# A change to a kernel

A Trainium2 kernel in Tile for eight cores. Each change is traced through the code before it is run; then its result is given, and at the end why.

## The inputs

From the reference program:

~~~python
kernel_name = 'mk_adaln_d1_jaxref_r8_c24b73'
~~~

The reference program's inputs, by name, type and shape, before any split over the cores:

~~~text
L0_attn_x: bfloat16 [4, 512, 256]
L0_attn_wq: bfloat16 [256, 256]
L0_attn_wk: bfloat16 [256, 256]
L0_attn_wv: bfloat16 [256, 256]
L0_attn_wo: bfloat16 [256, 256]
L0_ffn_gate_w: bfloat16 [32, 256]
L0_ffn_gate_up_proj: bfloat16 [32, 192, 256]
L0_ffn_down_proj: bfloat16 [32, 256, 96]
L0_ffn_shared_gate_w: bfloat16 [512, 256]
L0_ffn_shared_up_w: bfloat16 [512, 256]
L0_ffn_shared_down_w: bfloat16 [256, 512]
L0_ffn_shared_expert_gate_w: bfloat16 [1, 256]
L0_c: bfloat16 [4, 256]
L0_wmod: bfloat16 [256, 1536]
~~~

## The kernel

This version passes the check below.

~~~python
import concourse.bass as bass
import concourse.tile as tile
from concourse import mybir
from concourse.masks import make_identity
AF = mybir.ActivationFunctionType
ALU = mybir.AluOpType
AX = mybir.AxisListType
ET = mybir.EngineType
BF = mybir.dt.bfloat16
F32 = mybir.dt.float32
I32 = mybir.dt.int32
HEADROOM = 80.0
MAX_SPREAD = 148.0
FLAG_BITS = 0x3F7D70A4
EARLY = 3
GROUPS = [list(range(8))]
SIDES = ("left", "right")
def input_shard_spec():
    allc = ("core_a", "core_b", "hbm")
    return {
        "L0_attn_x": (("core_a", "core_b"), None, None),
        "L0_c": (("core_a", "core_b"), None),
        "L0_ffn_gate_up_proj": (allc, None, None),
        "L0_ffn_down_proj": (allc, None, None),
        "L0_ffn_shared_gate_w": (allc, None),
        "L0_ffn_shared_up_w": (allc, None),
        "L0_ffn_shared_down_w": (None, allc),
    }
def kernel(tc, ins, outs):
    nc = tc.nc
    x = ins["L0_attn_x"]
    wq, wk, wv, wo = (ins["L0_attn_w" + s] for s in "qkvo")
    gw = ins["L0_ffn_gate_w"]
    gu = ins["L0_ffn_gate_up_proj"]
    dn = ins["L0_ffn_down_proj"]
    sgw, suw, sdw = ins["L0_ffn_shared_gate_w"], ins["L0_ffn_shared_up_w"], ins["L0_ffn_shared_down_w"]
    segw = ins["L0_ffn_shared_expert_gate_w"]
    cin, wmod = ins["L0_c"], ins["L0_wmod"]
    out = outs[0]
    import contextlib
    with contextlib.ExitStack() as st:
        man = contextlib.ExitStack()
        man.enter_context(tc.manual_schedule(engines={ET.PE, ET.Activation, ET.DVE, ET.Pool}))
        cp = st.enter_context(tc.tile_pool(name="const", bufs=1))
        wp = st.enter_context(tc.tile_pool(name="work", bufs=2))
        pa = st.enter_context(tc.tile_pool(name="pacc", bufs=2, space=bass.MemoryType.PSUM))
        pt = st.enter_context(tc.tile_pool(name="ptp", bufs=2, space=bass.MemoryType.PSUM))
        pbx = [contextlib.ExitStack() for _ in range(2)]
        pbs = [pbx[i].enter_context(tc.tile_pool(name=f"pbig{i}", bufs=1, space=bass.MemoryType.PSUM, side=SIDES[i])) for i in range(2)]
        pms = [None, None]
        def to_moe(i):
            pbx[i].close()
            pms[i] = st.enter_context(tc.tile_pool(name=f"pmoe{i}", bufs=2, space=bass.MemoryType.PSUM, side=SIDES[i]))
        def big(i):
            return pbs[i % 2].tile([128, 1024], F32, name="big", tag="big")
        def acc():
            return pa.tile([128, 512], F32, name="acc", tag="acc")
        def tp(shape, dt):
            return pt.tile(shape, dt, name="tp", tag="tp")
        x_sb = cp.tile([128, 4, 256], BF, name="x_sb")
        xv = x[0].rearrange("(t p) d -> p t d", p=128)
        nc.sync.dma_start(out=x_sb[:, 0:2], in_=xv[:, 0:2])
        nc.scalar.dma_start(out=x_sb[:, 2:4], in_=xv[:, 2:4])
        w_sb = {nm: cp.tile([128, 2, 256], BF, name="w_sb_" + nm) for nm in "kqvo"}
        def wload(eng, nm, w):
            eng.dma_start(out=w_sb[nm][:], in_=w.rearrange("(b p) i -> p b i", p=128))
        cT = cp.tile([128, 2], BF, name="cT")
        nc.scalar.dma_start(out=cT[:], in_=cin[0].rearrange("(k p) -> p k", p=128))
        wload(nc.sync, "k", wk)
        wload(nc.scalar, "q", wq)
        wm = cp.tile([128, 2, 1536], BF, name="wm")
        wmv = wmod.rearrange("(k p) j -> p k j", p=128)
        gu_sb = cp.tile([128, 6, 256], BF, name="gu_sb")
        nc.sync.dma_start(out=wm[:, :, 0:512], in_=wmv[:, :, 0:512])
        nc.sync.dma_start(out=gu_sb[:], in_=gu.rearrange("e n d -> (e n) d").rearrange("(j p) d -> p j d", p=128))
        wload(nc.sync, "v", wv)
        dn_sb = cp.tile([128, 4, 2, 96], BF, name="dn_sb")
        nc.sync.dma_start(out=dn_sb[:].rearrange("p e b f -> p (e b) f"),
                          in_=dn.rearrange("e n d -> (e n) d").rearrange("(j p) d -> p j d", p=128))
        nc.sync.dma_start(out=wm[:, :, 512:1536], in_=wmv[:, :, 512:1536])
        sh_sb = cp.tile([128, 256], BF, name="sh_sb")
        nc.sync.dma_start(out=sh_sb[0:64], in_=sgw[:, :])
        nc.sync.dma_start(out=sh_sb[64:128], in_=suw[:, :])
        sd_sb = cp.tile([128, 2, 64], BF, name="sd_sb")
        nc.sync.dma_start(out=sd_sb[:], in_=sdw.rearrange("(b p) f -> p b f", p=128))
        gw_sb = cp.tile([33, 256], BF, name="gw_sb")
        nc.sync.dma_start(out=gw_sb[0:32], in_=gw[:, :])
        nc.sync.dma_start(out=gw_sb[32:33], in_=segw[:, :])
        wload(nc.sync, "o", wo)
        pid_sp = nc.sync.partition_id()
        own_sp = pid_sp % 2
        x_own = cp.tile([128, 2, 256], BF, name="x_own")
        nc.sync.dma_start(out=x_own[:], in_=x[0, bass.ds(own_sp * 256, 256), :].rearrange("(t p) d -> p t d", p=128))
        own_pe = nc.tensor.partition_id() % 2
        own_off = own_pe * 256
        wz = cp.tile([128, 512], BF, name="wz")
        ws = cp.tile([128, 1], F32, name="ws")
        wqT = cp.tile([128, 2, 16, 32], BF, name="wqT")
        wkT = cp.tile([128, 2, 16, 32], BF, name="wkT")
        identf = cp.tile([128, 128], F32, name="identf")
        ident = cp.tile([128, 128], BF, name="ident")
        mhalf = cp.tile([128, 4], F32, name="mhalf")
        ones16 = cp.tile([128, 1], F32, name="ones16")
        head = cp.tile([128, 1], F32, name="head")
        hmask = cp.tile([128, 4, 32], BF, name="hmask")
        bones = cp.tile([128, 80], F32, name="bones")
        bo4 = cp.tile([128, 4], F32, name="bo4")
        vaug = cp.tile([128, 4, 16, 17], BF, name="vaug")
        sel = cp.tile([128, 9, 128], BF, name="sel")
        modB = cp.tile([128, 6], F32, name="modB")
        gb = cp.tile([128, 256], F32, name="gb")
        gbr = cp.tile([128, 256], F32, name="gbr")
        gbm = cp.tile([128, 256], F32, name="gbm")
        gbn = cp.tile([128, 256], F32, name="gbn")
        screp = cp.tile([128, 2, 128], BF, name="screp")
        woT = cp.tile([128, 2, 256], BF, name="woT")
        gwf = cp.tile([128, 256], BF, name="gwf")
        cbs = [cp.tile([128, 128], BF, name=f"cb{t}") for t in range(2)]
        sdd = cp.tile([128, 2, 2, 64], BF, name="sdd")
        gwT = cp.tile([128, 2, 33], BF, name="gwT")
        gs_sb = cp.tile([128, 4, 4, 128], BF, name="gs_sb")
        ds_sb = cp.tile([128, 4, 256], BF, name="ds_sb")
        mv = cp.tile([128, 4, 2], F32, name="mv")
        h_tok = cp.tile([128, 4, 256], BF, name="h_tok")
        rstd = cp.tile([128, 4], F32, name="rstd")
        vcp, acp, gcp = nc.vector.tensor_copy, nc.scalar.copy, nc.gpsimd.tensor_copy
        def warm(n, cols=512):
            p = pt.tile([128, 512], F32, name="tp", tag="tp")
            for _ in range(n):
                nc.tensor.matmul(p[:, 0:cols], wz[:, 0:128], wz[:, 0:cols], start=True, stop=True)
        nc.vector.memset(wz[:], 0.0)
        nc.scalar.activation(ws[:], wz[:, 0:1], AF.Tanh)
        make_identity(nc, identf[:])
        nc.gpsimd.memset(mhalf[:], -0.5)
        nc.gpsimd.memset(bones[:], 0.0)
        nc.gpsimd.memset(hmask[:], 0.0)
        warm(6)
        nc.vector.memset(wkT[:], 0.0)
        nc.vector.memset(wqT[:], 0.0)
        qM = cp.tile([128, 2, 4, 4, 128], BF, name="qM")
        nc.gpsimd.memset(qM[:, 0, 2:4], 0.0)
        nc.gpsimd.memset(qM[:, 1], 0.0)
        bst = [cp.tile([128, 6], F32, name=f"bst{i}") for i in range(4)]
        def bn(i):
            nc.vector.bn_stats(bst[i][:], x_sb[:, i, :])
        def aggr(i):
            nc.vector.bn_aggr(mv[:, i, :], bst[i][:])
        def rs(i):
            nc.vector.tensor_scalar(rstd[:, i:i + 2], mv[:, i:i + 2, 1], 1e-5, None, op0=ALU.add)
            nc.gpsimd.tensor_tensor(rstd[:, i:i + 2], rstd[:, i:i + 2], mhalf[:, 0:2], op=ALU.pow)
        def norm(i):
            nc.vector.tensor_scalar(h_tok[:, i, :], x_sb[:, i, :], mv[:, i, 0:1], rstd[:, i:i + 1],
                                    op0=ALU.subtract, op1=ALU.mult)
        def wtr(nm, alloc=None):
            p = (alloc or tp)([128, 2, 256], BF)
            for k in range(2):
                for b in range(2):
                    nc.tensor.transpose(p[:, k, b * 128:(b + 1) * 128], w_sb[nm][:, b, k * 128:(k + 1) * 128], ident[:])
            return p
        def wev(p, dst, padded, engs):
            for k in range(2):
                if padded:
                    engs[k](dst[:, k, :, 0:16], p[:, k, :].rearrange("p (h d) -> p h d", d=16))
                else:
                    engs[k](dst[:, k, :], p[:, k, :])
        vcp(ident[:], identf[:])
        bn(0)
        bn(1)
        aggr(0)
        bn(2)
        aggr(1)
        rs(0)
        bn(3)
        aggr(2)
        aggr(3)
        rs(2)
        nc.vector.tensor_reduce(ones16[:], identf[:, 16:128:32], axis=AX.X, op=ALU.add)
        nc.vector.tensor_reduce(bo4[:], identf[:].rearrange("p (g r) -> p g r", g=4)[:, :, 0:16], axis=AX.X, op=ALU.add)
        nc.vector.tensor_scalar(head[:], ones16[:], HEADROOM, None, op0=ALU.mult)
        hc = cp.tile([128, 2], F32, name="hc")
        nc.vector.tensor_scalar(hc[:], cT[:], 0.5, None, op0=ALU.mult)
        thc = cp.tile([128, 2], F32, name="thc")
        nc.scalar.activation(thc[:], cT[:], AF.Tanh, scale=0.5)
        norm(0)
        norm(1)
        sc = cp.tile([128, 2], BF, name="sc")
        nc.vector.scalar_tensor_tensor(sc[:], thc[:], 1.0, hc[:], op0=ALU.add, op1=ALU.mult)
        wev(wtr("k"), wkT, True, (acp, acp))
        wev(wtr("q"), wqT, True, (acp, acp))
        norm(2)
        norm(3)
        modA = cp.tile([128, 4], F32, name="modA")
        pmA = tp([128, 4], F32)
        for q in range(2):
            for b in range(2):
                for k in range(2):
                    nc.tensor.matmul(pmA[:, 2 * q + b:2 * q + b + 1], wm[:, k, q * 256 + b * 128:q * 256 + b * 128 + 128],
                                     sc[:, k:k + 1], start=k == 0, stop=k == 1)
        vcp(modA[:, 0:2], pmA[:, 0:2])
        nc.vector.tensor_scalar(modA[:, 2:4], pmA[:, 2:4], 1.0, None, op0=ALU.add)
        vcp(hmask[:, :, 16], bo4[:])
        vcp(bones[:].rearrange("p (b r) -> p b r", r=20)[:, :, 0:4], bo4[:].unsqueeze(1).to_broadcast([128, 4, 4]))
        mine = [cp.tile([128, 3, 2, 128], BF, name=f"mine{k}") for k in range(2)]
        mine_d = cp.tile([128, 768], BF, name="mine_d")
        mine_s = cp.tile([128, 512], BF, name="mine_s")
        every = [cp.tile([128, 8, 768], BF, name=f"every{k}") for k in range(2)]
        every_d = cp.tile([128, 8, 768], BF, name="every_d")
        every_s = cp.tile([128, 8, 512], BF, name="every_s")
        def gutr(k):
            p = tp([128, 768], BF)[:] if k else pa.tile([128, 1024], BF, name="acc", tag="acc")[:, 0:768]
            for j in range(6):
                nc.tensor.transpose(p[:, j * 128:(j + 1) * 128], gu_sb[:, j, k * 128:(k + 1) * 128], ident[:])
            return p.rearrange("p (e g f c) -> p g f e c", e=4, g=2, f=3)
        def guev(p, k, g, cpy):
            cpy(mine[k][:, :, g, :].rearrange("p f (e c) -> p f e c", e=4), p[:, g])
        def spread(f, dst, src):
            with tc.collective(replica_groups=GROUPS, shared_outs=[dst[:]], sems=1, stream="w%d" % f) as cc:
                (recv,) = cc.sems
                inc = cc.remote_dma_broadcast_einops(dst[:], src, remote_sem=recv, repeat="R p f -> S p R f")
                cc.wait_inc(recv, inc, acquire=[dst[:]])
        hT = cp.tile([128, 2, 512], BF, name="hT")
        hb = [pbs[i].tile([128, 2048], BF, name="big", tag="big") for i in range(2)]
        hp = [hb[k][:, 0:512] for k in range(2)]
        def htr(i):
            for k in range(2):
                nc.tensor.transpose(hp[k][:, i * 128:(i + 1) * 128], h_tok[:, i, k * 128:(k + 1) * 128], ident[:])
        wvT = cp.tile([128, 2, 256], BF, name="wvT")
        dcp = cp.tile([128, 2, 3, 4, 32], BF, name="dcp")
        for i in range(4):
            htr(i)
        nc.vector.tensor_scalar(hT[:, 0, :], hp[0], modA[:, 2:3], modA[:, 0:1], op0=ALU.mult, op1=ALU.add)
        nc.scalar.activation(hT[:, 1, :], hp[1], AF.Identity, scale=modA[:, 3:4], bias=modA[:, 1:2])
        hold = {}
        pmS = cp.tile([128, 6], F32, name="pmS")
        def mod_a(qi):
            misc, q = hold["misc"], (3, 4, 2)[qi]
            for b in range(2):
                for k in range(2):
                    nc.tensor.matmul(misc[:, 2 * qi + b:2 * qi + b + 1], wm[:, k, q * 256 + b * 128:q * 256 + b * 128 + 128],
                                     sc[:, k:k + 1], start=k == 0, stop=k == 1)
        def mod_ev():
            vcp(pmS[:], hold["misc"][:, 0:6])
        def gwt_pe():
            for k in range(2):
                nc.tensor.matmul(hold["misc"][:, 64 + 33 * k:97 + 33 * k], gwf[:, k * 128:(k + 1) * 128], ident[:, 0:33], start=True, stop=True)
        def gwt_dve():
            vcp(gwT[:].rearrange("p k e -> p (k e)"), hold["misc"][:, 64:130])
        def gb_pe():
            p = hold["gb"] = acc()[:, 0:256]
            for k in range(2):
                nc.tensor.matmul(p, screp[:, k, :], wm[:, k, 1280:1536], start=k == 0, stop=k == 1)
        def gb_act():
            acp(gbr[:], hold["gb"])
        def mod_dve():
            sg = cp.tile([128, 2], F32, name="sga")
            mg = cp.tile([128, 2], F32, name="mga")
            src = pmS[:, 4:6]
            nc.vector.tensor_scalar(sg[:], src, 0.0, 2.0, op0=ALU.is_ge, op1=ALU.mult)
            nc.vector.tensor_scalar(mg[:], src, 0.25, None, op0=ALU.max)
            vcp(modB[:, 0:2], pmS[:, 0:2])
            nc.vector.scalar_tensor_tensor(mg[:], src, -1.0, mg[:], op0=ALU.mult, op1=ALU.max)
            nc.vector.tensor_scalar(modB[:, 2:4], pmS[:, 2:4], 1.0, None, op0=ALU.add)
            nc.vector.scalar_tensor_tensor(modB[:, 4:6], sg[:], -1.0, mg[:], op0=ALU.add, op1=ALU.mult)
            for b in range(2):
                nc.vector.tensor_scalar(w_sb["o"][:, b, :], w_sb["o"][:, b, :], modB[:, 4 + b:5 + b], None, op0=ALU.mult)
        nc.gpsimd.memset(vaug[:, :, :, 16:17], 1.0)
        kT = cp.tile([128, 4, 512], BF, name="kT")
        qT = cp.tile([128, 4, 256], BF, name="qT")
        kab = cp.tile([128, 4], F32, name="kab")
        ksum = cp.tile([128, 4], F32, name="ksum")
        qab = cp.tile([128, 4, 256], BF, name="qab")
        ubd = cp.tile([128, 4, 128], BF, name="ubd")
        def kproj(b, p):
            for k in range(2):
                nc.tensor.matmul(p, wkT[:, k, 4 * b:4 * b + 4, :].rearrange("p h d -> p (h d)"), hT[:, k, :], start=k == 0, stop=k == 1)
        def kevac(b, p, on_act):
            if on_act:
                nc.scalar.activation(kT[:, b, :], p, AF.Identity, bias=ones16[:], accum_out=ksum[:, b:b + 1])
            else:
                nc.vector.tensor_scalar(kT[:, b, :], p, ones16[:], 0.0, op0=ALU.add, op1=ALU.add, accum_out=ksum[:, b:b + 1])
        def kmax_r(b, eng=nc.vector):
            eng.tensor_reduce(kab[:, b:b + 1], kT[:, b, :], axis=AX.X, op=ALU.max, apply_absolute_value=True)
        def kmax_p(b, p):
            nc.vector.tensor_reduce(kab[:, b:b + 1], p, axis=AX.X, op=ALU.max, apply_absolute_value=True)
        def kmax_u(b):
            nc.vector.tensor_scalar(ubd[:, b, :], hmask[:].rearrange("p g r -> p (g r)"), kab[:, b:b + 1], -1.0, op0=ALU.mult, op1=ALU.mult)
        def kmax(b):
            kmax_r(b)
            kmax_u(b)
        pq = {}
        def qproj(b, slot):
            for k in range(2):
                nc.tensor.matmul(pq[b], wqT[:, k, 4 * b:4 * b + 4, :].rearrange("p h d -> p (h d)"),
                                 hT[:, k, bass.ds(own_off, 256)], start=slot == 0 and k == 0, stop=k == 1, skip_group_check=True)
        def qabs(b, src, n=1):
            nc.scalar.activation(qab[:, b:b + n, :].rearrange("p b q -> p (b q)"), src, AF.Abs)
        def bound(b):
            nc.tensor.matmul(pq[b], ubd[:, b, :], qab[:, b, :], start=False, stop=True, skip_group_check=True)
        def vproj(i2):
            p = tp([128, 2, 256], F32)
            for j in range(2):
                i = 2 * i2 + j
                for k in range(2):
                    nc.tensor.matmul(p[:, j, :], hT[:, k, i * 128:(i + 1) * 128], wvT[:, k, :], start=k == 0, stop=k == 1)
            return p
        def vevac(i2, p, cpy):
            cpy(vaug[:, 2 * i2:2 * i2 + 2, :, 0:16], p[:].rearrange("p t (h d) -> p t h d", d=16))
        units = [(t, b, gp) for t in range(2) for b in range(4) for gp in range(2)]
        sbuf = {}
        pv = {}
        def masked(u):
            return u >= 4
        def qmask(t, b, cpy=gcp, gs=range(4)):
            for g in gs:
                cpy(qM[32 * g:32 * g + 32, t, b, g, :], qT[32 * g:32 * g + 32, b, t * 128:(t + 1) * 128])
        def scores(u, s):
            t, b, gp = units[u]
            for kt in range(4):
                if masked(u):
                    nc.tensor.matmul(s[:, kt * 256:(kt + 1) * 256], kT[:, b, kt * 128:(kt + 1) * 128],
                                     qM[:, t, b, 2 * gp:2 * gp + 2, :].rearrange("p g q -> p (g q)"), start=True, stop=True)
                    continue
                for j in range(2):
                    g = 2 * gp + j
                    nc.tensor.matmul(s[:, j * 512 + kt * 128:j * 512 + (kt + 1) * 128],
                                     kT[32 * g:32 * g + 32, b, kt * 128:(kt + 1) * 128],
                                     qT[32 * g:32 * g + 32, b, t * 128:(t + 1) * 128], start=True, stop=True)
        def weigh(u, s, pr):
            nc.scalar.activation(pr[:], s[:], AF.Exp)
        def values(u, pr):
            t, b, gp = units[u]
            for j in range(2):
                h = 4 * b + 2 * gp + j
                for kt in range(4):
                    o = kt * 256 + j * 128 if masked(u) else j * 512 + kt * 128
                    nc.tensor.matmul(pv[t][:, h * 17:h * 17 + 17], pr[:, o:o + 128], vaug[:, kt, h, :], start=kt == 0, stop=kt == 3)
        prs = {}
        def expo(u):
            prs[u] = wp.tile([128, 1024], BF, name="pr", bufs=10)
            weigh(u, sbuf[u], prs[u])
        def snext(u, busy=0):
            sbuf[u] = big(u)
            if busy:
                nc.tensor.matmul(sbuf[u][:, 0:busy], wz[:, 0:128], wz[:, 0:busy], start=True, stop=True)
            scores(u, sbuf[u])
        def dum(t):
            if t not in pv:
                pv[t] = acc()
            for _ in range(2):
                nc.tensor.matmul(pv[t][:, 272:512], wz[:, 0:128], wz[:, 0:240], start=True, stop=True)
        def val(u):
            if units[u][0] not in pv:
                pv[units[u][0]] = acc()
            values(u, prs[u])
        def unit(u):
            expo(u)
            if u + 2 < len(units):
                snext(u + 2)
            val(u)
        def qevac(b, on_act=False):
            if on_act:
                nc.scalar.activation(qT[:, b, :], pq[b], AF.Identity, bias=head[:])
            else:
                nc.vector.tensor_scalar(qT[:, b, :], pq[b], head[:], None, op0=ALU.add)
        bonesv = bones[:, 0:64].rearrange("p (b h) -> p b h", h=16)
        kbd = cp.tile([128, 4, 128], BF, name="kbd")
        kmean = cp.tile([128, 4], F32, name="kmean")
        nmx = cp.tile([128, 1], F32, name="nmx")
        bnd = cp.tile([1, 1], F32, name="bnd")
        def check_a(part):
            if part == 0:
                nc.vector.tensor_scalar(kmean[:], ksum[:], 0.0, None, op0=ALU.max)
                nc.vector.scalar_tensor_tensor(kmean[:], ksum[:], -1.0, kmean[:], op0=ALU.mult, op1=ALU.max)
            else:
                nc.vector.scalar_tensor_tensor(kmean[:], kmean[:], 1.0 / 512.0, kab[:], op0=ALU.mult, op1=ALU.add)
                nc.vector.scalar_tensor_tensor(kbd[:, :, 0:16], bonesv, 1.0 / MAX_SPREAD, kmean[:].unsqueeze(2).to_broadcast([128, 4, 16]), op0=ALU.mult, op1=ALU.mult)
        def check_b():
            pc = hold["misc"]
            for b in range(4):
                nc.tensor.matmul(pc[:, 256:512], kbd[:, b], qab[:, b, :], start=b == 0, stop=b == 3)
        def check_m():
            nc.vector.tensor_reduce(nmx[:], hold["misc"][:, 256:512], axis=AX.X, op=ALU.max)
        def check_c():
            nc.tensor.matmul(hold["misc"][:, 16:32], nmx[:].to_broadcast([128, 128]), identf[:, 0:16], start=True, stop=True)
        def check_d():
            nc.vector.tensor_reduce(bnd[:], hold["misc"][0:1, 16:32], axis=AX.X, op=ALU.max)
        def rest_a_pe():
            pd = hold["pd"] = tp([128, 768], BF)
            for f in range(3):
                for b in range(2):
                    nc.tensor.transpose(pd[:, f * 256 + b * 128:f * 256 + (b + 1) * 128], dcp[:, b, f].rearrange("p e c -> p (e c)"), ident[:])
        def rest_a_dve():
            vcp(mine_d[:], hold["pd"][:])
        def rest_b_pe():
            ps = hold["ps"] = tp([128, 512], BF)
            for k in range(2):
                nc.tensor.transpose(ps[:, k * 128:(k + 1) * 128], sh_sb[:, k * 128:(k + 1) * 128], ident[:])
            for b in range(2):
                nc.tensor.transpose(ps[:, 256 + b * 128:256 + (b + 1) * 128], sdd[:, b].rearrange("p a f -> p (a f)"), ident[:])
        def rest_b_dve():
            vcp(mine_s[:], hold["ps"][:])
        def wo_pe():
            hold["wo"] = wtr("o")
        def wo_dve():
            wev(hold["wo"], woT, False, (vcp, vcp))
        def gate_b():
            nc.gpsimd.tensor_scalar(gbn[:], gbr[:], 0.0, -0.5, op0=ALU.is_ge, op1=ALU.add)
            nc.gpsimd.tensor_tensor(gbm[:], gbr[:], gbn[:], op=ALU.mult)
            nc.gpsimd.tensor_scalar(gbm[:], gbm[:], 0.125, 4.0, op0=ALU.max, op1=ALU.mult)
        def gate_c():
            nc.gpsimd.tensor_tensor(gb[:], gbm[:], gbn[:], op=ALU.mult)
        ds_g = cp.tile([128, 4, 256], BF, name="ds_g")
        def gated(gi):
            f, half = gi // 2, gi % 2
            w = every_d[:, half * 4:half * 4 + 4, f * 256:f * 256 + 256] if gi < 6 else ds_sb[:]
            nc.gpsimd.tensor_tensor(w if gi < 6 else ds_g[:], w, gb[:].unsqueeze(1).to_broadcast([128, 4, 256]), op=ALU.mult)
        for b in range(2):
            gcp(dcp[:, b], dn_sb[:, :, b, :].rearrange("p e (f c) -> p f e c", f=3))
        nc.gpsimd.memset(gwf[:], 0.0)
        nc.gpsimd.memset(sel[:], 0.0)
        gcp(gwf[0:33], gw_sb[:])
        for a in range(2):
            gcp(sdd[:, :, a, :], sd_sb[:])
        for t in range(2):
            nc.gpsimd.memset(cbs[t][:], 0.0)
        nc.gpsimd.memset(kbd[:], 0.0)
        gcp(screp[:], sc[:].unsqueeze(2).to_broadcast([128, 2, 128]))
        def kp(b):
            pk = tp([128, 512], F32)
            kproj(b, pk[:])
            return pk
        gp0 = gutr(0)
        pk0 = kp(0)
        q0 = acc()
        pq[0] = q0[:, 0:256]
        qproj(0, 0)
        for g in range(2):
            guev(gp0, 0, g, vcp)
        spread(0, every[0], mine[0][:].rearrange("p f g c -> p (f g c)"))
        kmax_p(0, pk0[:])
        qabs(0, pq[0])
        kmax_u(0)
        kevac(0, pk0[:], True)
        pk1 = kp(1)
        kmax_p(1, pk1[:])
        q1 = acc()
        pq[1] = q1[:, 0:256]
        qproj(1, 0)
        bound(0)
        pk2 = kp(2)
        qevac(0)
        kmax_u(1)
        qabs(1, pq[1])
        kevac(1, pk1[:], True)
        snext(0)
        snext(1)
        bound(1)
        pwv = wtr("v")
        q2 = acc()
        pq[2], pq[3] = q2[:, 0:256], q2[:, 256:512]
        qproj(2, 0)
        qproj(3, 1)
        kevac(2, pk2[:], False)
        expo(0)
        qevac(1)
        kmax_r(2)
        kmax_u(2)
        wev(pwv, wvT, False, (vcp, vcp))
        qabs(2, q2[:], 2)
        pk3 = kp(3)
        snext(2)
        bound(2)
        pv0_ = vproj(0)
        qevac(2)
        qmask(0, 2)
        qmask(1, 0)
        kevac(3, pk3[:], False)
        kmax_r(3)
        kmax_u(3)
        check_a(0)
        check_a(1)
        expo(1)
        snext(3)
        expo(2)
        vevac(0, pv0_, acp)
        pv1_ = vproj(1)
        hold["misc"] = acc()
        snext(4)
        bound(3)
        qevac(3)
        qmask(0, 3, vcp, (0, 1))
        qmask(0, 3, gcp, (2, 3))
        for b in range(1, 4):
            qmask(1, b)
        for qi in range(3):
            mod_a(qi)
        gwt_pe()
        expo(3)
        snext(5)
        check_b()
        check_m()
        expo(4)
        snext(6)
        gp1 = gutr(1)
        check_c()
        vevac(1, pv1_, vcp)
        check_d()
        expo(5)
        for g in range(2):
            guev(gp1, 1, g, vcp)
        spread(3, every[1], mine[1][:].rearrange("p f g c -> p (f g c)"))
        snext(7)
        expo(6)
        for u in range(1):
            val(u)
        fl = nc.values_load(bnd[0:1, 0:1].bitcast(I32), engines=[ET.PE, ET.DVE, ET.Activation], skip_runtime_bounds_check_because="bits of a float >= 0, only compared")
        for u in range(1, EARLY):
            val(u)
        nmz = cp.tile([128, 2, 4, 4, 32], BF, name="nmz")
        keep = cp.tile([128, 1], F32, name="keep")
        with tc.If(fl > FLAG_BITS), nc.allow_low_precision(reason="the row max may be rounded to bf16"):
            nc.vector.memset(nmz[:], 0.0)
            nc.vector.tensor_scalar(keep[:], ones16[:], -1.0, 1.0, op0=ALU.mult, op1=ALU.add)
            for t in range(2):
                for b in range(4):
                    for g in range(4):
                        s = sbuf[6 + g // 2][:, 512 * (g % 2):512 * (g % 2) + 512]
                        nc.tensor.matmul(s, qT[32 * g:32 * g + 16, b, t * 128:(t + 1) * 128], kT[32 * g:32 * g + 16, b, :], start=True, stop=True)
                        nc.vector.tensor_reduce(nmz[:, t, b, g, 16:17], s, axis=AX.X, op=ALU.max, negate=True)
            for t in range(2):
                for b in range(4):
                    s = sbuf[6 + b % 2][:, 0:128]
                    nc.tensor.matmul(s, nmz[:, t, b].rearrange("p g r -> p (g r)"), ident[:], start=True, stop=True)
                    nc.vector.scalar_tensor_tensor(qT[:, b, t * 128:(t + 1) * 128], qT[:, b, t * 128:(t + 1) * 128], keep[:], s,
                                                   op0=ALU.mult, op1=ALU.add)
            for t in range(2):
                for b in range(4):
                    if t or b > 1:
                        qmask(t, b, vcp)
            for u in range(7):
                scores(u, sbuf[6 + u % 2])
                weigh(u, sbuf[6 + u % 2], prs[u])
            for u in range(EARLY):
                values(u, prs[u])
            scores(7, sbuf[7])
        gcp(sel[0:32, 0:8].rearrange("p r (e f) -> p (r e) f", f=32), ident[0:32, 0:32].unsqueeze(2).to_broadcast([32, 32, 32]))
        nc.gpsimd.memset(sel[32:33, 8], 1.0)
        esv = every_s[:].rearrange("p (s a) f -> p s a f", a=2)
        def relayout():
            for a in range(2):
                gcp(gs_sb[:, :, :, 64 * a:64 * a + 64], esv[:, :, a, 0:256].rearrange("p s (c f) -> p s c f", f=64))
            for a in range(2):
                gcp(ds_sb[64 * a:64 * a + 64], esv[64 * a:64 * a + 64, :, a, 256:512])
        x1 = [cp.tile([128, 256], F32, name=f"x1_{t}") for t in range(2)]
        state = [{}, {}]
        def wtile(t, shape, dt, nm):
            state[t][nm] = wp.tile(shape, dt, name=nm)
            return state[t][nm]
        def pvv(t):
            return pv[t][:, 0:272].rearrange("p (h d) -> p h d", d=17)
        def dve0r(t):
            rz = wtile(t, [128, 16, 1], F32, "rz")
            nc.vector.reciprocal(rz[:], pvv(t)[:, :, 16:17])
        def dve0m(t):
            at = wtile(t, [128, 16, 16], BF, "at")
            nc.vector.tensor_tensor(at[:], pvv(t)[:, :, 0:16], state[t]["rz"][:].to_broadcast([128, 16, 16]), op=ALU.mult)
        def dve0(t):
            dve0r(t)
            dve0m(t)
        def pe0(t):
            p = state[t]["p"] = pa.tile([128, 2, 128], BF, name="acc", tag="acc") if t else tp([128, 2, 128], BF)
            for k in range(2):
                nc.tensor.transpose(p[:, k, :], state[t]["at"][:].rearrange("p h d -> p (h d)")[:, k * 128:(k + 1) * 128], ident[:])
        def dve1(t):
            vcp(wtile(t, [128, 2, 128], BF, "atT")[:], state[t]["p"][:])
        def pe1(t):
            p = state[t]["p"] = tp([128, 256], F32)
            for k in range(2):
                nc.tensor.matmul(p[:], state[t]["atT"][:, k, :], woT[:, k, :], start=k == 0, stop=k == 1)
        def dve2(t):
            nc.vector.tensor_tensor(x1[t][:], state[t]["p"][:], x_own[:, t, :], op=ALU.add)
            b6 = wtile(t, [128, 6], F32, "b6")
            mv2 = wtile(t, [128, 2], F32, "mv2")
            nc.vector.bn_stats(b6[:], x1[t][:])
            nc.vector.bn_aggr(mv2[:], b6[:])
            rs2 = wtile(t, [128, 1], F32, "rs2")
            nc.vector.tensor_scalar(rs2[:], mv2[:, 1:2], 1e-5, None, op0=ALU.add)
            nc.gpsimd.tensor_tensor(rs2[:], rs2[:], mhalf[:, 0:1], op=ALU.pow)
        def dve3(t):
            h2 = wtile(t, [128, 256], F32, "h2")
            nc.vector.tensor_scalar(h2[:], x1[t][:], state[t]["mv2"][:, 0:1], state[t]["rs2"][:], op0=ALU.subtract, op1=ALU.mult)
        def pe3(t):
            p = state[t]["p"] = tp([128, 2, 128], F32)
            for k in range(2):
                nc.tensor.transpose(p[:, k, :], state[t]["h2"][:, k * 128:(k + 1) * 128], identf[:])
        def dve4(t):
            p = state[t]["p"]
            h2T = wtile(t, [128, 2, 128], BF, "h2T")
            h2L = wtile(t, [128, 2, 128], BF, "h2L")
            h2Tf = wtile(t, [128, 2, 128], F32, "h2Tf")
            for k in range(2):
                if t:
                    nc.scalar.activation(h2Tf[:, k, :], p[:, k, :], AF.Identity, scale=modB[:, 2 + k:3 + k], bias=modB[:, k:k + 1])
                else:
                    nc.vector.tensor_scalar(h2Tf[:, k, :], p[:, k, :], modB[:, 2 + k:3 + k], modB[:, k:k + 1], op0=ALU.mult, op1=ALU.add)
            (acp if t else vcp)(h2T[:], h2Tf[:])
        def dve4l(t):
            nc.vector.tensor_tensor(state[t]["h2L"][:], state[t]["h2Tf"][:], state[t]["h2T"][:], op=ALU.subtract)
        def pe4h(t):
            pl = state[t]["p5"] = tp([128, 33], F32)
            for k in range(2):
                nc.tensor.matmul(pl[:], state[t]["h2T"][:, k, :], gwT[:, k, :], start=k == 0, stop=False)
        def pe4l(t):
            for k in range(2):
                nc.tensor.matmul(state[t]["p5"][:], state[t]["h2L"][:, k, :], gwT[:, k, :], start=False, stop=k == 1)
        def pe4(t):
            pe4h(t)
            pe4l(t)
        def dve5a(t):
            pl = state[t]["p5"]
            m8 = wtile(t, [128, 8], F32, "m8")
            nc.vector.max(m8[:], pl[:, 0:32])
            nm = wtile(t, [128, 1], F32, "nm")
            nc.vector.tensor_scalar(nm[:], m8[:, 0:1], -0.5 if t else -1.0, None, op0=ALU.mult)
        def soft(t, part):
            st_ = state[t]
            pl, m8, nm = st_["p5"], st_["m8"], st_["nm"]
            if part == 0:
                ex = wtile(t, [128, 32], F32, "ex")
                z = wtile(t, [128, 1], F32, "z")
                tg = wtile(t, [128, 1], F32, "tg")
                if t:
                    nc.scalar.activation(ex[:], pl[:, 0:32], AF.Tanh, scale=0.5, bias=nm[:])
                else:
                    nc.scalar.activation(ex[:], pl[:, 0:32], AF.Exp, bias=nm[:], accum_out=z[:])
                nc.scalar.activation(tg[:], pl[:, 32:33], AF.Tanh, scale=0.5)
                if t:
                    dn1 = wtile(t, [128, 32], F32, "dn1")
                    nc.vector.tensor_scalar(dn1[:], ex[:], -1.0, 1.0, op0=ALU.mult, op1=ALU.add)
            elif part == 1 and t:
                nc.vector.reciprocal(st_["dn1"][:], st_["dn1"][:])
            elif part == 2 and t:
                nc.vector.scalar_tensor_tensor(st_["ex"][:], st_["ex"][:], 1.0, st_["dn1"][:], op0=ALU.add, op1=ALU.mult, accum_out=st_["z"][:])
            elif part == 3:
                em = wtile(t, [128, 32], F32, "em")
                s4 = wtile(t, [128, 1], F32, "s4")
                nc.vector.scalar_tensor_tensor(em[:], pl[:, 0:32], m8[:, 3:4], st_["ex"][:], op0=ALU.is_ge, op1=ALU.mult, accum_out=s4[:])
                cb = state[t]["cb"] = cbs[t]
                nc.vector.tensor_scalar(cb[:, 32:33], st_["tg"][:], 1.0, 0.5, op0=ALU.add, op1=ALU.mult)
            elif part == 4:
                den = wtile(t, [128, 1], F32, "den")
                nc.vector.tensor_scalar(den[:], st_["z"][:], 1e-20, st_["s4"][:], op0=ALU.mult, op1=ALU.add)
            elif part == 5:
                nc.vector.reciprocal(st_["den"][:], st_["den"][:])
            elif part == 6:
                nc.vector.tensor_scalar(st_["cb"][:, 0:32], st_["em"][:], st_["den"][:], None, op0=ALU.mult)
        def dve5b(t):
            for part in range(7):
                soft(t, part)
        def pe5(t):
            p = state[t]["p"] = tp([128, 128], BF)
            nc.tensor.transpose(p[:], state[t]["cb"][:], ident[:])
        def dve6(t):
            vcp(wtile(t, [128, 128], BF, "cbT")[:], state[t]["p"][:])
        def w_pe(t, c):
            if "wt" not in state[t]:
                wtile(t, [128, 9, 128], BF, "wt")
            r0, n = 4 * c, (4, 4, 1)[c]
            p = state[t]["wp", c] = tp([128, n, 128], F32)
            for r in range(n):
                nc.tensor.matmul(p[:, r, :], sel[:, r0 + r, :], state[t]["cbT"][:], start=True, stop=True)
        def w_ev(t, c):
            r0, n = 4 * c, (4, 4, 1)[c]
            acp(state[t]["wt"][:, r0:r0 + n, :], state[t]["wp", c][:])
        gus, hhs = {}, {}
        y = {}
        def gate_up(t, gi, gs=(0, 1)):
            f, half = gi // 2, gi % 2
            h2T = state[t]["h2T"]
            for g in gs:
                s = gus[t, gi, g] = pms[G.index((t, gi)) % 2].tile([128, 512], F32, name="gu", tag="gu")
                for r4 in range(4):
                    for k in range(2):
                        if gi < 6:
                            lw = every[k][:, half * 4 + r4, f * 256 + g * 128:f * 256 + (g + 1) * 128]
                        else:
                            lw = gs_sb[:, r4, 2 * k + g, :]
                        nc.tensor.matmul(s[:, r4 * 128:(r4 + 1) * 128], lw, h2T[:, k, :], start=k == 0, stop=k == 1)
        aas, bbs = {}, {}
        def silu(t, gi):
            aas[t, gi] = wp.tile([128, 512], BF, name="aa", bufs=3)
            nc.scalar.activation(aas[t, gi][:], gus[t, gi, 0][:], AF.Silu)
        def glu_b(t, gi):
            bbs[t, gi] = wp.tile([128, 512], BF, name="bb", bufs=3)
            nc.vector.tensor_tensor(bbs[t, gi][:], aas[t, gi][:], gus[t, gi, 1][:], op=ALU.mult)
        def glu_h(t, gi):
            half = gi % 2
            wt = state[t]["wt"]
            hh = wp.tile([128, 4, 128], BF, name="hh", bufs=3)
            wsl = wt[:, half * 4:half * 4 + 4, :] if gi < 6 else wt[:, 8:9, :].to_broadcast([128, 4, 128])
            nc.vector.tensor_tensor(hh[:], bbs[t, gi][:].rearrange("p (r q) -> p r q", r=4), wsl, op=ALU.mult)
            hhs[t, gi] = hh
        def glu_aw(t, gi):
            aw = aas[t, gi, 1] = wp.tile([128, 4, 128], BF, name="aw", bufs=1)
            nc.vector.tensor_tensor(aw[:], aas[t, gi][:].rearrange("p (r q) -> p r q", r=4),
                                    state[t]["wt"][:, 8:9, :].to_broadcast([128, 4, 128]), op=ALU.mult)
        def glu_hw(t, gi):
            aw = aas[t, gi, 1]
            hh = hhs[t, gi] = wp.tile([128, 4, 128], BF, name="hh", bufs=3)
            for r in range(2):
                nc.vector.tensor_tensor(hh[:, 2 * r:2 * r + 2, :], aw[:, 2 * r:2 * r + 2, :],
                                        gus[t, gi, 1][:, 256 * r:256 * r + 256].rearrange("p (r q) -> p r q", r=2), op=ALU.mult)
        def down(t, gi):
            f, half = gi // 2, gi % 2
            def rw(r4, lo, hi):
                return every_d[:, half * 4 + r4, f * 256 + lo:f * 256 + hi] if gi < 6 else (ds_g if t else ds_sb)[:, r4, lo:hi]
            if t and gi > 2:
                if gi == 3:
                    y["h"] = [acc(), tp([128, 512], F32)]
                for c in range(2):
                    for r4 in range(4):
                        nc.tensor.matmul(y["h"][c][:, 0:128], hhs[t, gi][:, r4, :], rw(r4, c * 128, c * 128 + 128),
                                         start=(gi == 3 and r4 == 0), stop=(gi == 6 and r4 == 3))
                return
            if t not in y:
                y[t] = acc()
            for r4 in range(4):
                nc.tensor.matmul(y[t][:, 0:256], hhs[t, gi][:, r4, :], rw(r4, 0, 256),
                                 start=(gi == 0 and r4 == 0), stop=(gi == (2 if t else 6) and r4 == 3))
        outv = out.rearrange("b s d -> (b s) d").rearrange("(r a p) d -> a p r d", r=8, a=2, p=128)
        def accum(t):
            yo = wp.tile([128, 256], F32, name="yo")
            nc.vector.tensor_tensor(yo[:], y[t][:, 0:256], gb[:], op=ALU.mult)
            return yo
        def share(om, oe, parts):
            n = 128 // parts
            sl = [slice(c * n, c * n + n) for c in range(parts)]
            with tc.collective(replica_groups=GROUPS, shared_outs=[oe[v] for v in sl], sems=parts, stream="o%d" % parts) as cc:
                incs = [cc.remote_dma_broadcast_einops(oe[v], om[v], remote_sem=r, repeat="R p f -> S p R f")
                        for v, r in zip(sl, cc.sems)]
                for v, r, inc in zip(sl, cc.sems, incs):
                    cc.wait_inc(r, inc, acquire=[oe[v]])
        om = [cp.tile([128, 256], BF, name=f"om{t}") for t in range(2)]
        oe = [cp.tile([128, 8, 256], BF, name=f"oe{t}") for t in range(2)]
        def finish0():
            nc.gpsimd.tensor_tensor(om[0][:], accum(0)[:], x1[0][:], op=ALU.add)
            share(om[0], oe[0], 1)
            for r0, r1 in ((0, 3), (3, 6), (6, 8)):
                nc.sync.dma_start(out=outv[0][:, r0:r1], in_=oe[0][:, r0:r1])
        def partial():
            nc.gpsimd.tensor_tensor(x1[1][:], accum(1)[:], x1[1][:], op=ALU.add)
        def finish1():
            cs = [slice(c * 128, c * 128 + 128) for c in range(2)]
            for c in range(2):
                nc.vector.tensor_tensor(om[1][:, cs[c]], y["h"][c][:, 0:128], x1[1][:, cs[c]], op=ALU.add)
            share(om[1], oe[1], 4)
            for c in range(4):
                (nc.sync, nc.scalar)[c % 2].dma_start(out=outv[1][32 * c:32 * c + 32], in_=oe[1][32 * c:32 * c + 32])
        def run(t, *fs):
            for f in fs:
                f(t)
        snext(8)
        expo(7)
        mod_ev()
        gwt_dve()
        mod_dve()
        for u in range(EARLY, 6):
            val(u)
        snext(9)
        expo(8)
        val(6)
        val(7)
        wo_pe()
        snext(10)
        expo(9)
        dve0(0)
        wo_dve()
        run(0, pe0, dve1)
        snext(11)
        expo(10)
        run(0, pe1)
        run(0, dve2)
        val(8)
        snext(12)
        expo(11)
        val(9)
        rest_a_pe()
        rest_a_dve()
        spread(1, every_d, mine_d[:])
        run(0, dve3)
        snext(13)
        expo(12)
        val(10)
        snext(14)
        expo(13)
        run(0, pe3, dve4, dve4l)
        val(11)
        snext(15)
        expo(14)
        G = [(t, g) for t in range(2) for g in range(7)]
        to_moe(0)
        val(12)
        val(13)
        expo(15)
        to_moe(1)
        val(14)
        gate_up(0, 0, (0,))
        run(0, pe4, dve5a)
        dve5b(0)
        gate_up(0, 0, (1,))
        gate_up(0, 1)
        gb_pe()
        val(15)
        silu(0, 0)
        silu(0, 1)
        run(1, dve0r)
        run(0, pe5, dve6)
        rest_b_pe()
        w_pe(0, 0)
        w_ev(0, 0)
        gb_act()
        glu_b(0, 0)
        rest_b_dve()
        spread(2, every_s, mine_s[:])
        gate_b()
        gate_up(0, 2)
        silu(0, 2)
        w_pe(0, 1)
        w_ev(0, 1)
        run(1, dve0m)
        run(1, pe0)
        glu_h(0, 0)
        N = len(G)
        for i, (t, g) in enumerate(G):
            nx = G[i + 2] if i + 2 < N else None
            if i == 0:
                gate_up(0, 3, (0,))
                down(t, g)
            elif i == 1:
                gate_up(0, 3, (1,))
            elif i == 6:
                gate_up(*nx)
                down(t, g)
                run(1, pe5, dve6)
                gate_up(*G[i + 3], (0,))
            elif i == 7:
                gate_up(*nx, (1,))
                gate_up(*G[i + 3], (0,))
            elif i == 8:
                gate_up(*nx, (1,))
            elif i == 4:
                gate_up(*nx)
                run(1, pe4)
            elif i == N - 3:
                gate_up(*nx, (1,))
            elif nx:
                gate_up(*nx)
            if nx and i != N - 3 and i:
                silu(*nx)
            if i == 0:
                w_pe(0, 2)
                w_ev(0, 2)
            if i == N - 4:
                gate_up(*G[N - 1], (0,))
                silu(*G[N - 1])
            if i + 1 == N - 1:
                glu_aw(*G[i + 1])
                glu_hw(*G[i + 1])
            elif i + 1 < N:
                if i != 1:
                    glu_b(*G[i + 1])
                if i == 0:
                    run(1, dve1, pe1)
                if i == 3:
                    run(1, dve4l)
                if i == 4:
                    run(1, dve5a)
                if i == 5:
                    soft(1, 3)
                    soft(1, 4)
                if i == N - 4:
                    partial()
                if i == 6:
                    w_pe(1, 0)
                    w_ev(1, 0)
                glu_h(*G[i + 1])
            if i == 1:
                run(1, dve3)
            if i == 4:
                for part in range(3):
                    soft(1, part)
            if i == 7:
                finish0()
            if i == 5:
                soft(1, 5)
                soft(1, 6)
            if i == 0:
                glu_b(0, 2)
                run(1, dve2)
            if i != 6 and i:
                down(t, g)
            if i == 2:
                run(1, pe3, dve4)
            if i in (3, 4, 5):
                gated(i)
            if i == 8:
                gated(6)
            if i == 1:
                relayout()
                gate_c()
            if i == 6 or i == 8:
                w_pe(1, i // 2 - 2)
                w_ev(1, i // 2 - 2)
            if i == N - 1:
                finish1()
        man.close()
~~~

## The check

Each version is built for the chip and then run in the instruction-level simulator with its race detector on. The run must end, and the outputs must be finite and agree with the reference within bounds. A version can fail by a data race, a semaphore race, a deadlock, NaN or inf, wrong values, a read of memory that it has not written, or a refusal by the build. The simulator fills memory that was never written with NaN and refuses most reads of bytes that still belong to an earlier tile. Tile gives a tile its slot at its first write; tiles of one tag take their slots in the order in which the code first writes them, while other ready work may be reordered; a deadlock over slots is found when the kernel is built.

## Change 1, to the kernel above

~~~diff
--- before.py
+++ after.py
@@ -303,8 +303,8 @@
                 for k in range(2):
                     nc.tensor.matmul(p[:, j, :], hT[:, k, i * 128:(i + 1) * 128], wvT[:, k, :], start=k == 0, stop=k == 1)
             return p
-        def vevac(i2, p, cpy):
-            cpy(vaug[:, 2 * i2:2 * i2 + 2, :, 0:16], p[:].rearrange("p t (h d) -> p t h d", d=16))
+        def vevac(i2, p, cpy, j0=0, j1=2):
+            cpy(vaug[:, 2 * i2 + j0:2 * i2 + j1, :, 0:16], p[:, j0:j1].rearrange("p t (h d) -> p t h d", d=16))
         units = [(t, b, gp) for t in range(2) for b in range(4) for gp in range(2)]
         sbuf = {}
         pv = {}
@@ -498,12 +498,14 @@
         expo(3)
         snext(5)
         check_b()
+        vevac(1, pv1_, vcp, 0, 1)
         check_m()
+        vevac(1, pv1_, vcp, 1, 2)
         expo(4)
         snext(6)
         gp1 = gutr(1)
+        val(0)
         check_c()
-        vevac(1, pv1_, vcp)
         check_d()
         expo(5)
         for g in range(2):
@@ -511,7 +513,7 @@
         spread(3, every[1], mine[1][:].rearrange("p f g c -> p (f g c)"))
         snext(7)
         expo(6)
-        for u in range(1):
+        for u in range(1, 1):
             val(u)
         fl = nc.values_load(bnd[0:1, 0:1].bitcast(I32), engines=[ET.PE, ET.DVE, ET.Activation], skip_runtime_bounds_check_because="bits of a float >= 0, only compared")
         for u in range(1, EARLY):
~~~

### Trace

1. Hunks in order.
 - `vevac` gains `j0=0, j1=2`. It slices `vaug[:, 2*i2+j0:2*i2+j1, :, 0:16]` and `p[:, j0:j1]`.
 - The single `vevac(1, pv1_, vcp)` becomes two DVE copies on either side of `check_m()`. They touch `vaug` rows 2 and 3 and the `tp` tile `pv1_`.
 - `val(0)` now stands between `gutr(1)` and `check_c()`. It touches `pv[0]` (tag `acc`), `prs[0]` and `vaug`.
 - The old `vevac` after `check_c` goes.
 - `range(1)` becomes `range(1, 1)`, which is empty.

2. Shapes of `vevac`. The remaining caller, `vevac(0, pv0_, acp)`, takes the defaults, so `vaug[:, 0:2]` and `p[:, 0:2]` are the old operands. With i2=1, j 0..1: the output is `vaug[:, 2:3, :, 0:16]`, [128,1,16,16]; the input `p[:, 0:1]` is [128,1,256], rearranged to [128,1,16,16]. With j 1..2 it is row 3 and `p[:, 1:2]`. Rows 2 and 3 are each covered once. The source is fp32 PSUM read by VectorE and the target is bf16 SBUF, both legal for that engine. The second slice starts 1024 bytes into the tile, which is aligned.

3. Is `pv1_` complete when the first half copy runs? `pv1_ = vproj(1)` issues all four matmuls before `hold["misc"] = acc()` and `snext(4)`. Both copies read the tile after those writes, and Tile orders read after write through semaphores. No PE write enters that bank between the two copies, since the next `tp` tile is `gp1`; its slot is the next question.

4. Slots of `tp`, two buffers. The last four first writes are `pk3`, `pv0_`, `pv1_`, `gp1`, alternating A, B, A, B. `gp1` needs `pv0_` gone, whose reader is `vevac(0, pv0_, acp)` on ACT, issued before `vproj(1)`. Even if `gp1` needed `pv1_`, its readers now sit earlier in the code than before and wait on nothing later than `check_b`. No slot cycle arises here.

5. Slots of `acc`, two buffers. First writes run: `gutr(0)` A, `q0` B, `q1` A, `q2` B, `misc` A, then `pv[0]` B. The move makes `pv[0]` claim B before `check_c` instead of after `expo(6)`. Does anything still read `q2`? Its users are `qproj(2,0)`, `qproj(3,1)`, `qabs(2, q2[:], 2)`, `bound(2)`, `bound(3)`, `qevac(2)` and `qevac(3)`; all stand before `mod_a`. The If block uses `qT`, `kT` and `sbuf`, never `pq`. Slot B is therefore free without help from anything after `val(0)`. No other `acc()` lies between the old and new place (`gutr(1)` takes `tp`), so the tag's order is unchanged.

6. Could PE block for ever at `val(0)`? It needs `prs[0]` from `expo(0)`, far earlier on ACT. It also needs `vaug` rows 0..3. Rows 0,1 come from ACT's `vevac(0)`, rows 2,3 from the two DVE copies, and column 16 from the Pool memset. The second copy stands behind `check_m` on DVE. `check_m` waits on `check_b`, which PE issued ahead of `snext(6)`, `gutr(1)` and `val(0)`. `snext(6)` waits on `expo(4)`, which needs only `snext(4)`. Every edge points back in program order.

7. The flag chain: `check_c` reads `nmx` from `check_m` and writes `misc[16:32]`, then `check_d` writes `bnd`. Removing a DVE copy between `check_c` and `check_d` leaves that data dependence tracked. `values_load` on PE, DVE and Activation still follows `check_d`.

8. Accumulation bits: `values(0)` writes h=0, columns 0:17, and h=1, columns 17:34, each with kt 0 start and kt 3 stop. The second start clears the bank's bits only after the first group is finished, and clearing leaves data alone. `check_c` writes with start into `misc`, which is the other bank. `misc[0:6]` and 64:130 keep their data for `mod_ev` and `gwt_dve`.

9. Is unit 0 lost or doubled? The emptied loop emits nothing; `range(1, EARLY)` still emits 1 and 2; the later loop and single `val` calls emit 3 upward. In the If, `values(u, prs[u])` for 0..2 rewrites those columns with fresh starts, so the early product is replaced when the flag fires. `prs[0]` stays live through those If accesses, so the ten-buffer `pr` tag behaves as before.

10. Weighing: no fault was found. The riskiest new access is `val(0)` reading `vaug[:, 3]` early, while taking `q2`'s slot. It is closed by `vevac(1, pv1_, vcp, 1, 2)` standing before it and by `qevac(3)` long before. The forecast is a pass, with a small remainder for builder behaviour.

Verdict before the run: it passes the check (chance of passing: 95 in 100).

### Result

The version passed the check.

## Why change 1 passed

A near version read memory that it had not written, or went out of bounds:

~~~text
concourse.bass_interp.WorkerFailure: Worker process crashed during simulation: 1 (exit code 1), 2 (exit code 1), 4 (exit code 1), 5 (exit code 1), 6 (exit code 1)
Worker 1 raised RuntimeError: Attempt to read data for sbuf tensor vaug_160 (id: 31) accessed memory that's partially uninitialized
(The other workers' errors are in this exception's `raised`, and on stderr.)
~~~

From that version to this one:

~~~diff
--- before.py
+++ after.py
@@ -304,6 +304,6 @@
                     nc.tensor.matmul(p[:, j, :], hT[:, k, i * 128:(i + 1) * 128], wvT[:, k, :], start=k == 0, stop=k == 1)
             return p
-        def vevac(i2, p, cpy):
-            cpy(vaug[:, 2 * i2:2 * i2 + 2, :, 0:16], p[:].rearrange("p t (h d) -> p t h d", d=16))
+        def vevac(i2, p, cpy, j0=0, j1=2):
+            cpy(vaug[:, 2 * i2 + j0:2 * i2 + j1, :, 0:16], p[:, j0:j1].rearrange("p t (h d) -> p t h d", d=16))
         units = [(t, b, gp) for t in range(2) for b in range(4) for gp in range(2)]
         sbuf = {}
@@ -499,5 +499,7 @@
         snext(5)
         check_b()
+        vevac(1, pv1_, vcp, 0, 1)
         check_m()
+        vevac(1, pv1_, vcp, 1, 2)
         expo(4)
         snext(6)
@@ -505,5 +507,4 @@
         val(0)
         check_c()
-        vevac(1, pv1_, vcp)
         check_d()
         expo(5)
~~~

The place most easily broken is `val(0)` in its new position. `values(0)` reads `vaug[:, kt, h, :]` for kt 0 to 3, 17 columns each. Rows 0 and 1 come from `vevac(0, pv0_, acp)`; column 16 comes from the Pool memset; columns 0 to 15 of rows 2 and 3 come only from the copies of `pv1_`. The lines `vevac(1, pv1_, vcp, 0, 1)` and `vevac(1, pv1_, vcp, 1, 2)` stand ahead of `val(0)` in the code, so Tile records read after write and PE waits for both.

The near version kept `vevac(1, pv1_, vcp)` after `val(0)` and `check_c()`. Tile takes dependencies from the order in which the code issues accesses, so that copy could only be ordered behind the read, as a write after read. The message says `vaug_160` was read while "partially uninitialized". It names the tensor but not the instruction; the likely first one is unit 0, h=0, kt=2, where column 16 was set and the other 16 were not.

The deciding rule is the check's refusal of never-written memory, together with Tile's access tracking. The earlier claim on the `acc` slot is safe too: the last reader of `q2`, `qevac(3)`, stands long before `val(0)`.

The trace in hindsight. The forecast was right. Step 6 decided it: it listed the writers of all four `vaug` rows and of column 16 and placed each ahead of `val(0)`; step 10 named that read as the riskiest. Step 5 recounts correctly: `gutr(0)` A, `q0` B, `q1` A, `q2` B, `misc` A, `pv[0]` B. Step 4 also holds, with `gp1` taking the slot of `pv0_`. The pass settles the doubt left in step 10 about builder behaviour: no slot deadlock was found. The `If` path discussed in step 9 is not shown to have been taken, and a chip run is not run.

To carry over. When a reading call is moved earlier in a Tile kernel, check that each writer of every row and column it reads is issued before it in the code, since a writer left behind becomes a write after the read rather than its source.
